# A change to a kernel

A Trainium2 kernel in Tile. Each change is traced through the code before it is run; then its result is given, and at the end why.

## The inputs

The reference program's inputs, by name, type and shape:

~~~text
x: float32 [4096, 256]
adj: float32 [4096, 4096]
L0_gnn_W: float32 [256, 256]
L0_gnn_b: float32 [256]
L0_gnn_a: float32 [8, 64]
L1_gnn_weight: float32 [256, 256]
L1_gnn_bias: float32 [256]
L2_gnn_W1: float32 [64, 256]
L2_gnn_W2: float32 [64, 64]
L2_gnn_W3: float32 [64, 256]
L2_gnn_U1: float32 [2, 256, 256]
L2_gnn_U2: float32 [2, 256, 256]
L2_gnn_ln_g: float32 [256]
L2_gnn_ln_b: float32 [256]
L3_gnn_W: float32 [512, 256]
L3_gnn_b: float32 [256]
~~~

## The kernel

This version passes the check below. Parts that the changes do not touch are left out, as marked.

~~~python
import math
from contextlib import ExitStack
import concourse.bass as bass
import concourse.tile as tile
from concourse import mybir
from concourse._compat import with_exitstack
# ... lines 7 to 12 stand in the diff
AX = mybir.AxisListType
PSUM = bass.MemoryType.PSUM
DRAM = bass.MemoryType.DRAM
P = 128
EPS = 1e-5
TOP_P = 0.9
BIG = 2.0 ** 100
LOG_LIFT = 0.6418538861723947
LEAST_BITS = 0x38000000
FREE_BITS = 27
QUANTILE = (0.000390757, -0.00995808, 0.0915907, -0.0693084, -4.75469)
# ... lines 24 to 26 left out
def row_broadcast(v, n):
    return bass.AP(tensor=v.tensor, offset=v.offset, ap=[[0, P], [1, n]])
class Net:
    def __init__(self, ctx, tc, args, out):
        self.ctx, self.tc, self.nc, self.out = ctx, tc, tc.nc, out
        self.__dict__.update(args)
        self.N, self.D = self.x.shape
        self.NB = self.N // P
        assert self.D == 256 and self.N % 1024 == 0 and self.N <= 4096
        self.rows = lambda a: a.rearrange("(b p) d -> p b d", p=P)
    def constants(self):
        nc = self.nc
        pool = self.ctx.enter_context(self.tc.tile_pool(name="const", bufs=1))
        self.ident = pool.tile([P, P], F32, name="ident")
        make_identity(nc, self.ident)
        self.eps = pool.tile([P, 1], F32, name="eps")
        nc.vector.memset(self.eps, EPS)
        self.deg = pool.tile([P, self.NB], F32, name="deg")
        self.X = pool.tile([P, self.NB, self.D], F32, name="X")
    def layernorm(self, pool, dst, src, gain=None, bias=None):
        nc = self.nc
        n = src.shape[1]
        stats = pool.tile([P, n, nc.vector.BN_STATS_DIM], F32, name="ln_stats")
        mv = pool.tile([P, n, nc.vector.BN_AGGR_DIM], F32, name="ln_mv")
        rstd = pool.tile([P, n], F32, name="ln_rstd")
        for q in range(n):
            nc.vector.bn_stats(stats[:, q, :], src[:, q, :])
            nc.vector.bn_aggr(mv[:, q, :], stats[:, q, :])
        std = pool.tile([P, n], F32, name="ln_std")
        nc.scalar.activation(std, mv[:, :, 1], AF.Sqrt, bias=self.eps)
        nc.vector.reciprocal(rstd, std)
        for q in range(n):
            nc.vector.tensor_scalar(dst[:, q, :], src[:, q, :], mv[:, q, 0:1], rstd[:, q:q + 1],
                                    op0=ALU.subtract, op1=ALU.mult)
            if gain is not None:
                nc.vector.tensor_mul(dst[:, q, :], dst[:, q, :], gain)
                nc.vector.tensor_add(dst[:, q, :], dst[:, q, :], bias)
    def transposed(self, psum, pool, src, name, bufs=2, out=None):
        nc = self.nc
        n = src.shape[1]
        if out is None:
            out = pool.tile([P, 2, n * P], F32, name=name, bufs=bufs)
        for c in range(2):
            ps = psum.tile([P, 512], F32, name="ps_tp")
            for q in range(n):
                nc.tensor.transpose(ps[:, q * P:(q + 1) * P], src[:, q, c * P:(c + 1) * P], self.ident)
            nc.scalar.copy(out[:, c, :], ps[:, :n * P])
        return out
    def load_w(self, pool, w, name):
        t = pool.tile([P, w.shape[0] // P, w.shape[1]], F32, name=name)
        self.nc.scalar.dma_start(t, w.rearrange("(c p) m -> p c m", p=P))
        return t
    def load_row(self, pool, v, name):
        n = v.shape[0]
# ... lines 81 to 94 stand in the diff
        C1 = C + 1
        IT = 512
        Q = IT // P
        G = min(8, NB)
        with ExitStack() as ctx:
            pool = ctx.enter_context(tc.tile_pool(name="l0", bufs=1))
            work = ctx.enter_context(tc.tile_pool(name="l0w", bufs=2))
            nfa = pool.tile([P, NB, H, C1], F32, name="nfa")
            lp = pool.tile([P, NB, H], F32, name="lp")
            lc = pool.tile([P, NB, H], F32, name="lc")
            lc02 = pool.tile([P, NB, H], F32, name="lc02")
            xr = self.rows(self.x)
            for g in range(NB // 4):
                nc.sync.dma_start(X[:, 4 * g:4 * g + 4, :], xr[:, 4 * g:4 * g + 4, :])
            with ExitStack() as pre:
                wp = pre.enter_context(tc.tile_pool(name="l0pre", bufs=1))
                ps = pre.enter_context(tc.tile_pool(name="l0ps", bufs=2, space=PSUM))
                w0 = self.load_w(wp, self.w0t, "w0")
                b0 = self.load_row(wp, self.b0, "b0")
                a_bc = wp.tile([P, 2, H, C], F32, name="a_bc")
                for s in range(2):
                    nc.scalar.dma_start(
                        a_bc[:, s],
                        bass.AP(tensor=self.a0.tensor, offset=self.a0.offset + s * C,
                                ap=[[0, P], [2 * C, H], [1, C]]))
                nc.vector.memset(nfa[:, :, :, C:C1].rearrange("p b h c -> p b (h c)"), 1.0)
                for g in range(NB // 4):
                    xT = self.transposed(ps, wp, X[:, 4 * g:4 * g + 4, :], "xT")
                    for q in range(4):
                        b = 4 * g + q
                        pn = ps.tile([P, 512], F32, name="ps_nf")
                        for c in range(2):
                            nc.tensor.matmul(pn[:, :D], xT[:, c, q * P:(q + 1) * P], w0[:, c, :],
                                             start=(c == 0), stop=(c == 1))
                        nf = nfa[:, b, :, 0:C]
                        nc.vector.tensor_add(nf, pn[:, :D].rearrange("p (h c) -> p h c", h=H),
                                             b0.rearrange("p (h c) -> p h c", h=H))
                        for s, dst in ((0, lp), (1, lc)):
                            prod = wp.tile([P, H, C], F32, name="prod", bufs=2)
                            nc.vector.tensor_mul(prod, nf, a_bc[:, s])
                            nc.vector.tensor_reduce(dst[:, b, :], prod, AX.X, ALU.add)
                nc.vector.tensor_scalar_mul(lc02.rearrange("p b h -> p (b h)"),
                                            lc.rearrange("p b h -> p (b h)"), 0.2)
            penp = ctx.enter_context(tc.tile_pool(name="l0pen", bufs=6))
            ep = ctx.enter_context(tc.tile_pool(name="l0e", bufs=2))
            ps_bc = ctx.enter_context(tc.tile_pool(name="l0bc", bufs=2, space=PSUM))
            ps_o = ctx.enter_context(tc.tile_pool(name="l0o", bufs=2, space=PSUM))
            ps_t = ctx.enter_context(tc.tile_pool(name="l0t", bufs=1, space=PSUM))
            ps_z = ctx.enter_context(tc.tile_pool(name="l0z", bufs=1, space=PSUM))
            for it in range(self.N // IT):
                i0 = it * Q
                pens = []
                for g in range(NB // G):
                    t = penp.tile([P, G, IT], F32, name="pen")
                    for q in range(Q):
                        nc.sync.dma_start(t[:, :, q * P:(q + 1) * P],
                                          self.adjt[i0 + q, :, g * G:(g + 1) * G, :])
                    flat = t.rearrange("p g i -> p (g i)")
                    nc.vector.tensor_scalar(flat, flat, 0.0, -BIG, op0=ALU.is_equal, op1=ALU.mult)
                    pens.append(t)
                zs = work.tile([P, Q, H, C1], F32, name="zs", bufs=1)
                for q in range(Q):
                    pz = ps_z.tile([P, 512], F32, name="pz")
                    for jc in range(NB):
                        nc.tensor.matmul(pz[:, :H * C1], pens[jc // G][:, jc % G, q * P:(q + 1) * P],
# ... lines 160 to 165 stand in the diff
                def largest(h):
                    acc = work.tile([P, IT], F32, name="acc")
                    for jc in range(NB):
                        pen = pens[jc // G][:, jc % G, :]
                        if jc == 0:
                            nc.vector.tensor_scalar_add(acc, pen, lc[:, jc, h:h + 1])
                        else:
                            nc.vector.scalar_tensor_tensor(acc, pen, lc[:, jc, h:h + 1], acc,
                                                           op0=ALU.add, op1=ALU.max)
                    pt = ps_t.tile([P, 512], F32, name="pt")
                    for q in range(Q):
                        nc.tensor.transpose(pt[:, q * P:(q + 1) * P], acc[:, q * P:(q + 1) * P], self.ident)
                    m = work.tile([P, Q], F32, name="m")
                    nc.vector.tensor_reduce(m, pt.rearrange("p (q k) -> p q k", q=Q), AX.X, ALU.max)
                    lph = lp[:, i0:i0 + Q, h]
                    nc.vector.tensor_add(m, m, lph)
                    nc.vector.scalar_tensor_tensor(m, m, 0.2, m, op0=ALU.mult, op1=ALU.max)
                    nc.vector.tensor_max(m, m, hz)
                    parts = work.tile([P, 2, Q], F32, name="parts")
                    nc.vector.tensor_sub(parts[:, 0, :], lph, m)
                    nc.vector.scalar_tensor_tensor(parts[:, 1, :], lph, 0.2, m, op0=ALU.mult, op1=ALU.subtract)
                    e0 = work.tile([P, Q], F32, name="e0", bufs=3)
                    nc.vector.tensor_scalar(e0, m, -1.0, 0.0, op0=ALU.mult, op1=ALU.min)
                    nc.scalar.activation(e0, e0, AF.Exp)
                    bc = ps_bc.tile([P, 2, IT], F32, name="bc")
                    for s in range(2):
                        for q in range(Q):
                            nc.tensor.matmul(bc[:, s, q * P:(q + 1) * P],
                                             parts[:, s, q:q + 1].to_broadcast([P, P]), self.ident,
                                             start=True, stop=True)
                    return bc, e0
                def attend(h, bc, e0):
                    po = ps_o.tile([C1, IT], F32, name="po")
                    for g in range(NB // 2):
                        e1 = ep.tile([P, 2, IT], F32, name="e1", bufs=3)
                        e2 = ep.tile([P, 2, IT], F32, name="e2", bufs=2)
                        for k in range(2):
                            jc = 2 * g + k
                            nc.scalar.activation(e2[:, k, :], bc[:, 1, :], AF.Identity, bias=lc02[:, jc, h:h + 1])
                            nc.vector.scalar_tensor_tensor(e1[:, k, :], bc[:, 0, :], lc[:, jc, h:h + 1], e2[:, k, :],
                                                           op0=ALU.add, op1=ALU.max)
                        jc = 2 * g
                        pen = pens[jc // G][:, jc % G:jc % G + 2, :]
                        nc.vector.tensor_tensor(e1, e1, pen, ALU.min)
                        nc.scalar.activation(e1, e1, AF.Exp)
                        for k in range(2):
                            jc = 2 * g + k
                            nc.tensor.matmul(po, nfa[:, jc, h, :], e1[:, k, :],
                                             start=(jc == 0), stop=(jc == NB - 1))
                    oT = work.tile([C1, IT], F32, name="oT")
                    nc.scalar.copy(oT, po)
                    pt = ps_t.tile([P, 512], F32, name="pt")
                    for q in range(Q):
                        nc.tensor.transpose(pt[:, q * C1:(q + 1) * C1], oT[:, q * P:(q + 1) * P],
                                            self.ident[:C1, :C1])
                    o = work.tile([P, Q, C1], F32, name="o")
                    nc.vector.tensor_mul(o, zs[:, :, h, :], e0.unsqueeze(2).to_broadcast([P, Q, C1]))
                    nc.vector.tensor_add(o, o, pt[:, :Q * C1].rearrange("p (q c) -> p q c", q=Q))
                    r = work.tile([P, Q], F32, name="r")
                    nc.vector.reciprocal(r, o[:, :, C])
                    nc.vector.tensor_mul(y[:, :, h * C:(h + 1) * C], o[:, :, :C],
                                         r.unsqueeze(2).to_broadcast([P, Q, C]))
# ... lines 228 to 231 left out
                xs = X[:, i0:i0 + Q, :]
                nc.vector.tensor_add(xs, xs, y)
                self.layernorm(work, xs, xs)
    def layer1(self):
        nc, tc, NB, D, X = self.nc, self.tc, self.NB, self.D, self.X
        with ExitStack() as ctx:
            pool = ctx.enter_context(tc.tile_pool(name="l1", bufs=1))
            work = ctx.enter_context(tc.tile_pool(name="l1w", bufs=2))
            psum = ctx.enter_context(tc.tile_pool(name="l1ps", bufs=2, space=PSUM))
            w1 = self.load_w(pool, self.w1, "w1")
            bias = self.load_row(pool, self.b1, "bias1")
            diag = pool.tile([P, NB], F32, name="diag")
            with nc.allow_non_contiguous_dma(reason="the diagonal"):
                nc.scalar.dma_start(
# ... lines 246 to 253 stand in the diff
                    ps = psum.tile([P, 512], F32, name="ps_sup")
# ... lines 255 to 274 stand in the diff
        A = 64
        HALF = N // 2
        with ExitStack() as ctx:
            pool = ctx.enter_context(tc.tile_pool(name="l2", bufs=1))
            work = ctx.enter_context(tc.tile_pool(name="l2w", bufs=2))
            psum = ctx.enter_context(tc.tile_pool(name="l2ps", bufs=2, space=PSUM))
            ps1 = ctx.enter_context(tc.tile_pool(name="l2ps1", bufs=1, space=PSUM))
            dram = ctx.enter_context(tc.tile_pool(name="l2d", bufs=1, space=DRAM))
            w1 = self.load_w(pool, self.aw1t, "aw1")
            w3 = pool.tile([P, 2, 2, A], F32, name="aw3")
            w2 = pool.tile([A, 2, A], F32, name="aw2")
            for s in range(2):
                nc.scalar.dma_start(w3[:, :, s, :], self.aw3t.rearrange("(c p) m -> p c m", p=P))
                nc.scalar.dma_start(w2[:, s, :], self.aw2t)
            us = []
            for n in range(2):
                us.append([self.load_w(pool, self.u1t[n], f"u1_{n}"), self.load_w(pool, self.u2t[n], f"u2_{n}")])
            gain = self.load_row(pool, self.ln_g, "ln_g")
            lnb = self.load_row(pool, self.ln_b, "ln_b")
            rdeg = pool.tile([P, NB], F32, name="rdeg")
            nc.vector.tensor_scalar_add(rdeg, self.deg, 1.0)
            nc.vector.reciprocal(rdeg, rdeg)
            start = pool.tile([P, 2], I32, name="start")
            nc.vector.memset(start[:, 0:1], LEAST_BITS)
            nc.vector.memset(start[:, 1:2], LEAST_BITS | 1 << (FREE_BITS - 1))
# ... lines 300 to 307 stand in the diff
                nc.vector.memset(cs[:, i:i + 1], v)
            spread = pool.tile([P, NB], F32, name="spread")
            hvar = pool.tile([P, NB], F32, name="hvar")
            qsp = pool.tile([P, NB], F32, name="qsp")
            lnr = pool.tile([P, NB], F32, name="lnr")
            Zs = pool.tile([P, NB], F32, name="Zs")
            above = pool.tile([P, NB], F32, name="above")
            cuts = pool.tile([P, NB], F32, name="cuts")
            hids = pool.tile([P, NB], F32, name="hids")
            ties = pool.tile([P, NB], F32, name="ties")
            M = N // 256
# ... lines 319 to 326 stand in the diff
                ws = work.tile([P, 4096], F32, name="e", bufs=3)
# ... lines 328 to 339 stand in the diff
                    self.transposed(psum, work, src[:, 4 * g:4 * g + 4, :], None, out=xT)
                    pk = psum.tile([P, 512], F32, name="ps_tp")
                    for c in range(2):
# ... lines 343 to 360 stand in the diff
                    nc.sync.dma_start(qd[:, g * 512:(g + 1) * 512], qs[:, g * 512:(g + 1) * 512])
# ... lines 362 to 380 stand in the diff
                nc.scalar.activation(lnr, lnr, AF.Identity, scale=0.5, bias=cs[:, 0:1])
# ... lines 382 to 392 stand in the diff
                    pl = psum.tile([P, 2, 512], F32, name="ps_logit", bufs=2)
                    for s in range(2):
                        nc.tensor.matmul(pl[:, s, :], q[s * A:(s + 1) * A, :],
                                         kT[s * A:(s + 1) * A, c * 512:(c + 1) * 512], start=True, stop=True)
                    to = e2[:, :, c * 512:(c + 1) * 512]
                    if exp:
                        nc.scalar.activation(to, pl, AF.Exp, accum_out=exp["sums"][:, c:c + 1])
                    else:
                        nc.scalar.copy(to, pl)
            def small(name, n=1, bufs=2):
                return work.tile([P, n], F32, name=name, bufs=bufs)
            def fma(out, x, scale, bias, func=AF.Identity):
                nc.scalar.activation(out, x, func, scale=scale, bias=bias)
                return out
            def scores(b, above):
                q = work.tile([P, P], F32, name="q", bufs=2)
                nc.sync.dma_start(q, qd[:, b * P:(b + 1) * P])
                e = work.tile([P, N], F32, name="e", bufs=3)
                zp = small("zp", HALF // 512)
                product(q, e, sums=zp)
                Z = Zs[:, b:b + 1]
                nc.vector.tensor_reduce(Z, zp, AX.X, ALU.add)
                t = small("t")
                nc.scalar.activation(t, Z, AF.Ln, scale=(1 - TOP_P) / N)
                fma(t, t, -1.0, hvar[:, b:b + 1], AF.Relu)
                fma(t, t, -1.0, cs[:, 8:9], AF.Relu)
                u = small("u")
                fma(u, t, QUANTILE[0], cs[:, 2:3])
                for k in (3, 4):
                    fma(u, u, t, cs[:, k:k + 1])
                fma(u, u, t, qsp[:, b:b + 1])
                c1 = small("c1", bufs=3)
                nc.scalar.activation(c1, u, AF.Exp, scale=spread[:, b:b + 1])
                nc1 = small("nc1")
                nc.scalar.mul(nc1, c1, -1.0)
                ri = small("ri", bufs=3)
                nc.scalar.activation(u, u, AF.Square)
                fma(ri, u, 0.5, lnr[:, b:b + 1], AF.Exp)
                w = small("w", bufs=3)
                nc.scalar.mul(w, Z, ri)
                nc.scalar.mul(w, w, -TOP_P)
                far = small("far", bufs=3)
                few = small("few")
                fma(few, ri, above, cs[:, 6:7], AF.Relu)
                fma(few, few, 1e9, cs[:, 9:10])
                fma(far, ri, above, cs[:, 10:11], AF.Square)
                fma(far, far, 1.0, few)
                fs = small("fs", 4)
                for s in range(2):
                    for i, f in ((0, AF.Relu), (2, AF.Sign)):
                        ja = work.tile([P, HALF], BF16, name="ja", bufs=1)
                        nc.scalar.activation(ja, e[:, s * HALF:(s + 1) * HALF], f, bias=nc1,
                                             accum_out=fs[:, i + s:i + s + 1])
                S1 = small("S1", bufs=3)
                n1 = small("n1")
                fma(n1, fs[:, 2:3], 0.5, cs[:, 7:8])
                fma(n1, fs[:, 3:4], 0.5, n1)
                fma(S1, n1, c1, fs[:, 0:1])
                fma(S1, S1, 1.0, fs[:, 1:2])
                c2 = small("c2", bufs=3)
                fma(c2, c1, 1.0, w)
                fma(c2, S1, ri, c2)
                g1 = small("g1", bufs=3)
                fma(g1, Z, -TOP_P, S1)
                return e, b, c1, c2, S1, g1, ri, w, far
            def nucleus(e, b, c1, c2, S1, g1, ri, w, far, evals):
                Z = Zs[:, b:b + 1]
                thr = small("thr")
                nc.scalar.mul(thr, Z, TOP_P)
                def evaluate(name, c):
                    S = small(name)
                    junk = work.tile([P, N], BF16, name="v", bufs=1)
                    nc.vector.scalar_tensor_tensor(junk, e, c, e, op0=ALU.is_ge, op1=ALU.mult, accum_out=S)
                    return S
                def refined(k, S0, g0, c, ri):
                    ic, gw, sq = small(f"ic{k}"), small(f"gw{k}"), small(f"sq{k}")
                    nc.vector.reciprocal(ic, c)
                    nc.scalar.mul(gw, g0, ic)
                    nc.scalar.activation(sq, gw, AF.Square)
                    fma(sq, sq, 1.0, cs[:, 11:12])
                    nc.scalar.mul(sq, sq, ri)
# ... lines 474 to 487 left out
                if evals == 1:
                    c_w = small("c_w")
                    fma(c_w, c, 1.0, w)
                    S = evaluate("S2", c)
                    nc.vector.scalar_tensor_tensor(hi, S, ri, c_w, op0=ALU.mult, op1=ALU.add)
                    nc.vector.tensor_scalar(hi, hi, low, far, op0=ALU.max, op1=ALU.mult)
                else:
                    now = refined(2, S1, g1, c, ri)
                    S2 = evaluate("S2", c)
                    ri = now(S2)
# ... lines 498 to 503 left out
                    ri = now(S3)
# ... lines 505 to 509 left out
                for s in range(2):
                    v = work.tile([P, HALF], F32, name="v", bufs=1)
                    ec = e[:, s * HALF:(s + 1) * HALF]
                    nc.vector.scalar_tensor_tensor(v, ec, hi, ec, op0=ALU.is_lt, op1=ALU.mult,
                                                   accum_out=sb[:, s:s + 1])
# ... lines 515 to 561 left out
            def settled():
# ... lines 563 to 579 left out
                pt = psum.tile([P, 512], F32, name="ps_tp")
# ... lines 581 to 583 left out
                pt = psum.tile([P, 512], F32, name="ps_tp")
                nc.tensor.transpose(pt[:1, :NB], each, self.ident[:NB, :NB])
                row = work.tile([1, NB + 1], I32, name="row", bufs=1)
# ... lines 587 to 600 left out
            def exact_nucleus(e, Z):
                CH = 1024
                thr = work.tile([P, 1], F32, name="thr")
                nc.vector.tensor_scalar_mul(thr, Z, TOP_P)
                junk = work.tile([P, N], BF16, name="v", bufs=1)
                t, cand = start[:, 0:1], start[:, 1:2]
                for bit in range(FREE_BITS - 1, -1, -1):
                    S = work.tile([P, 1], F32, name="S")
                    nc.vector.scalar_tensor_tensor(junk, e, cand.bitcast(F32), e, op0=ALU.is_ge, op1=ALU.mult,
                                                   accum_out=S)
# ... lines 611 to 619 left out
                S = work.tile([P, 1], F32, name="S")
                nc.vector.scalar_tensor_tensor(junk, e, tf, e, op0=ALU.is_gt, op1=ALU.mult, accum_out=S)
# ... lines 622 to 626 left out
                sums = work.tile([P, N // CH], F32, name="sums")
                before = -1.0
                for c in range(N // CH):
                    ec = e[:, c * CH:(c + 1) * CH]
                    two = work.tile([P, 2, CH], F32, name="v", bufs=1)
                    eq, cnt = two[:, 0, :], two[:, 1, :]
                    nc.vector.tensor_scalar(eq, ec, tf, None, op0=ALU.is_equal)
                    nc.vector.tensor_tensor_scan(cnt, ones.to_broadcast([P, CH]), eq, before, op0=ALU.mult, op1=ALU.add)
                    last = work.tile([P, 1], F32, name="last")
                    nc.vector.tensor_copy(last, cnt[:, CH - 1:CH])
                    before = last
                    nc.vector.scalar_tensor_tensor(eq, cnt, lim[:, 0:1], eq, op0=ALU.is_ge, op1=ALU.mult)
                    nc.vector.scalar_tensor_tensor(ec, ec, tf, ec, op0=ALU.is_ge, op1=ALU.mult)
                    nc.vector.scalar_tensor_tensor(ec, eq, lim[:, 1:2], ec, op0=ALU.mult, op1=ALU.add,
                                                   accum_out=sums[:, c:c + 1])
                r = work.tile([P, 1], F32, name="r")
                nc.vector.tensor_reduce(r, sums, AX.X, ALU.add)
# ... lines 644 to 650 stand in the diff
                    for k in range(4):
                        jc = 4 * g + k
                        nc.tensor.transpose(pt[:, k * P:(k + 1) * P], e[:, jc * P:(jc + 1) * P], self.ident)
                    aT = work.tile([P, 512], F32, name="aT", bufs=2)
# ... lines 655 to 684 stand in the diff
                    if b + 2 < NB:
                        stage[b + 2] = scores(b + 2, ABOVE[step])
                    if b + 1 < NB:
                        rs[b + 1] = nucleus(*stage[b + 1], evals=1 + step)
# ... lines 689 to 719 stand in the diff
            pool = ctx.enter_context(tc.tile_pool(name="l3", bufs=1))
            work = ctx.enter_context(tc.tile_pool(name="l3w", bufs=2))
            psum = ctx.enter_context(tc.tile_pool(name="l3ps", bufs=2, space=PSUM))
            w = self.load_w(pool, self.w3, "w3")
            bias = self.load_row(pool, self.b3, "bias3")
            rdeg = pool.tile([P, NB], F32, name="rdeg3")
            nc.vector.tensor_scalar_max(rdeg, self.deg, 1.0)
            nc.vector.reciprocal(rdeg, rdeg)
# ... lines 728 to 736 stand in the diff
                for k, t in enumerate((xT, aT)):
                    for c in range(2):
                        nc.tensor.matmul(ph[:, :D], t[:, c, :], w[:, 2 * k + c, :],
                                         start=(k == 0 and c == 0), stop=(k == 1 and c == 1))
                h = work.tile([P, 1, D], F32, name="h")
                nc.vector.tensor_add(h[:, 0], ph[:, :D], bias)
                nc.vector.scalar_tensor_tensor(h[:, 0], h[:, 0], 0.0, X[:, b, :], op0=ALU.max, op1=ALU.add)
                y = work.tile([P, 1, D], F32, name="y")
                self.layernorm(work, y, h)
                nc.scalar.dma_start(out[:, b, :], y[:, 0])
@with_exitstack
# ... lines 748 to 754 stand in the diff
def kernel(**inputs):
    import numpy as np
    import concourse.bacc as bacc
    from concourse.bass_utils import run_bass_kernel_spmd
    get = {k: np.asarray(v) for k, v in inputs.items()}
    n, d = get["x"].shape
    nb = n // P
    laid = {
        "x": get["x"],
        "adjt": get["adj"].reshape(nb, P, nb, P).transpose(0, 3, 2, 1),
# ... lines 765 to 772 left out
        "u1t": get["L2_gnn_U1"].transpose(0, 2, 1),
        "u2t": get["L2_gnn_U2"].transpose(0, 2, 1),
        "ln_g": get["L2_gnn_ln_g"],
        "ln_b": get["L2_gnn_ln_b"],
        "w3": get["L3_gnn_W"],
# ... lines 778 to 790 left out
~~~

## The check

Each version is built for the chip and then run in the instruction-level simulator with its race detector on. The run must end, and the outputs must be finite and agree with the reference within bounds. A version can fail by a data race, a semaphore race, a deadlock, NaN or inf, wrong values, a read of memory that it has not written, or a refusal by the build. The simulator fills memory that was never written with NaN and refuses most reads of bytes that still belong to an earlier tile. Tile gives a tile its slot at its first write; tiles of one tag take their slots in the order in which the code first writes them, while other ready work may be reordered; a deadlock over slots is found when the kernel is built.

## Change 1, to the kernel above

~~~diff
--- before.py
+++ after.py
@@ -7,6 +7,7 @@
 from concourse.masks import make_identity
 F32 = mybir.dt.float32
 I32 = mybir.dt.int32
+F32R = mybir.dt.float32r
 BF16 = mybir.dt.bfloat16
 AF = mybir.ActivationFunctionType
 ALU = mybir.AluOpType
@@ -81,14 +82,26 @@
         t = pool.tile([P, n], F32, name=name)
         self.nc.scalar.dma_start(t, row_broadcast(v, n))
         return t
+    def split(self, dst, src):
+        self.nc.scalar.copy(dst[:, 0, :], src)
+        self.nc.vector.tensor_sub(dst[:, 1, :], src, dst[:, 0, :].bitcast(F32))
+    def open_split(self):
+        pool = self.ctx.enter_context(self.tc.tile_pool(name="split", bufs=1))
+        self.XD = pool.tile([P, self.NB, 2, self.D], F32R, name="XD")
+    def adj_copy(self):
+        pool = self.ctx.enter_context(self.tc.tile_pool(name="adjs", bufs=1, space=DRAM))
+        self.adjs = pool.tile([self.NB, P, self.NB, P], F32, name="adjs")
+        for b in range(self.NB):
+            self.nc.gpsimd.dma_start(self.adjs[b], self.adjt[b])
     def adj_product(self, pool, ps, b, rhs, bufs=5, G=8):
         nc = self.nc
         for g in range(self.NB // G):
-            a = pool.tile([P, G, P], F32, name="adj_piece", bufs=bufs)
-            nc.sync.dma_start(a, self.adjt[bass.ds(b, 1), :, g * G:(g + 1) * G, :].rearrange("o p g i -> (o p) g i"))
+            a = pool.tile([P, G, P], F32R, name="adj_piece", bufs=bufs)
+            nc.sync.dma_start(a.bitcast(F32), self.adjs[bass.ds(b, 1), :, g * G:(g + 1) * G, :].rearrange("o p g i -> (o p) g i"))
             for k in range(G):
                 jc = g * G + k
-                nc.tensor.matmul(ps, a[:, k, :], rhs(jc), start=(jc == 0), stop=(jc == self.NB - 1))
+                nc.tensor.matmul(ps, a[:, k, :], rhs(jc).rearrange("p s d -> p (s d)"),
+                                 start=(jc == 0), stop=(jc == self.NB - 1))
     def layer0(self):
         nc, tc, NB, D, X = self.nc, self.tc, self.NB, self.D, self.X
         H, C = 8, 32
@@ -160,6 +173,8 @@
                                          nfa[:, jc].rearrange("p h c -> p (h c)"),
                                          start=(jc == 0), stop=(jc == NB - 1))
                     nc.scalar.mul(zs[:, q].rearrange("p h c -> p (h c)"), pz[:, :H * C1], -1.0 / BIG)
+                nc.vector.tensor_scalar(self.deg[:, i0:i0 + Q], zs[:, :, 0, C], -1.0, float(self.N),
+                                        op0=ALU.mult, op1=ALU.add)
                 hz = work.tile([P, Q], F32, name="hz")
                 nc.vector.tensor_scalar(hz, zs[:, :, 0, C], 0.0, -BIG, op0=ALU.is_equal, op1=ALU.mult)
                 y = work.tile([P, Q, D], F32, name="y", bufs=1)
@@ -246,8 +261,9 @@
                     diag,
                     bass.AP(tensor=self.adjt.tensor, offset=self.adjt.offset,
                             ap=[[NB * P + 1, P], [P * NB * P + P, NB]]))
-            sup = pool.tile([P, NB, D + 1], F32, name="sup")
-            nc.vector.memset(sup[:, :, D], 1.0)
+            dg = pool.tile([P, NB], F32R, name="dg")
+            nc.vector.tensor_copy(dg, diag)
+            XD = self.XD
             for g in range(NB // 4):
                 xT = self.transposed(psum, work, X[:, 4 * g:4 * g + 4, :], "xT")
                 for q in range(4):
@@ -255,20 +271,21 @@
                     for c in range(2):
                         nc.tensor.matmul(ps[:, :D], xT[:, c, q * P:(q + 1) * P], w1[:, c, :],
                                          start=(c == 0), stop=(c == 1))
-                    nc.vector.tensor_copy(sup[:, 4 * g + q, :D], ps[:, :D])
+                    self.split(XD[:, 4 * g + q], ps[:, :D])
             pd = psum.tile([P, 512], F32, name="ps_sup")
             for jc in range(NB):
-                nc.tensor.matmul(pd[:, :D], diag[:, jc:jc + 1].to_broadcast([P, P]), sup[:, jc, :D],
+                nc.tensor.matmul(pd, dg[:, jc:jc + 1].to_broadcast([P, P]), XD[:, jc].rearrange("p s d -> p (s d)"),
                                  start=(jc == 0), stop=(jc == NB - 1))
             row = pool.tile([P, D], F32, name="row1")
             nc.vector.tensor_add(row, pd[:, :D], bias)
+            nc.vector.tensor_add(row, row, pd[:, D:])
             for b in range(NB):
                 ps = psum.tile([P, 512], F32, name="ps_adj")
-                self.adj_product(work, ps[:, :D + 1], b, lambda jc: sup[:, jc, :])
-                nc.scalar.copy(self.deg[:, b:b + 1], ps[:, D:D + 1])
+                self.adj_product(work, ps, b, lambda jc: XD[:, jc])
                 xb = X[:, b:b + 1, :]
                 nc.gpsimd.tensor_add(xb[:, 0], xb[:, 0], row)
                 nc.vector.tensor_add(xb[:, 0], xb[:, 0], ps[:, :D])
+                nc.vector.tensor_add(xb[:, 0], xb[:, 0], ps[:, D:])
                 self.layernorm(work, xb, xb)
     def layer2(self):
         nc, tc, NB, D, X, N = self.nc, self.tc, self.NB, self.D, self.X, self.N
@@ -300,8 +317,6 @@
             ones = pool.tile([P, 1], F32, name="ones")
             nc.vector.memset(ones, 1.0)
             kT = pool.tile([P, HALF], F32, name="kT")
-            Xf1 = pool.tile([P, NB, D], F32, name="Xf1")
-            Xa1 = pool.tile([P, NB, D], F32, name="Xa1")
             consts = [math.log(math.sqrt(2 * math.pi) / N), *QUANTILE, -FEW, 0.5 * N, 14.0, 0.75, 0.5, 400.0]
             cs = pool.tile([P, len(consts)], F32, name="cs")
             for i, v in enumerate(consts):
@@ -319,8 +334,14 @@
             tin = pool.tile([P, NB, M], F32, name="tin")
             tto = pool.tile([P, NB, M], BF16, name="tto")
             qd = dram.tile([P, N], F32, name="qd")
-            xd = dram.tile([P, NB, D], F32, name="xd")
-            nc.scalar.dma_start(xd, X)
+            xd = dram.tile([NB, P, 2, D], F32, name="xd")
+            xad = dram.tile([NB, P, D], F32, name="xad")
+            xfd = dram.tile([NB, P, 2, D], F32, name="xfd")
+            xo = dram.tile([NB, P, D], F32, name="xo")
+            XD = self.XD
+            for b in range(NB):
+                self.split(XD[:, b], X[:, b, :])
+                nc.scalar.dma_start(xd[b, :, 0, :], X[:, b, :])
             def at(b):
                 return bass.ds(b, 1)
             def keys(src):
@@ -328,12 +349,13 @@
                 kr = ws[:, 0:NB * (A + 1)].rearrange("p (b m) -> p b m", m=A + 1)
                 o = NB * (A + 1)
                 q1 = ws[:A, o:o + 512]
-                mom = ws[:A, o + 512:o + 512 + A + 1]
-                prod = ws[:A, 0:512]
-                id2 = ws[:A, o + 1624:o + 1752].rearrange("p (s m) -> p s m", s=2)
+                mom = ws[:A, o + 512:o + 641]
+                id2 = ws[:A, o + 648:o + 776].rearrange("p (s m) -> p s m", s=2)
+                xT = ws[:, o + 776:o + 1800].rearrange("p (c m) -> p c m", c=2)
+                qg = work.tile([P, 4096], F32, name="e", bufs=3)
                 for s in range(2):
                     nc.vector.tensor_copy(id2[:, s, :], self.ident[:A, :A])
-                xT = ws[:, o + 600:o + 1624].rearrange("p (c m) -> p c m", c=2)
+                nc.vector.tensor_copy(mom[:, :A], self.ident[:A, :A])
                 nc.vector.memset(kr[:, :, A:A + 1], 1.0)
                 qs = work.tile([P, N], F32, name="e", bufs=3)
                 for g in range(NB // 4):
@@ -343,18 +365,18 @@
                         nc.tensor.matmul(pk, w3[:, c].rearrange("p s m -> p (s m)"), xT[:, c, :],
                                          start=(c == 0), stop=(c == 1))
                     s, where = divmod(g * 512, HALF)
-                    nc.vector.tensor_copy(kT[s * A:(s + 1) * A, where:where + 512], pk[s * A:(s + 1) * A, :])
-                    pr = psum.tile([P, 512], F32, name="ps_tp")
-                    for q in range(4):
-                        for c in range(2):
-                            nc.tensor.matmul(pr[:, q * A:(q + 1) * A], xT[:, c, q * P:(q + 1) * P], w3[:, c, 0, :],
-                                             start=(c == 0), stop=(c == 1))
-                    nc.vector.tensor_copy(kr[:, 4 * g:4 * g + 4, :A],
-                                          pr[:, :4 * A].rearrange("p (q m) -> p q m", q=4))
+                    half = slice(s * A, (s + 1) * A)
+                    nc.vector.tensor_copy(kT[half, where:where + 512], pk[half, :])
                     pq = psum.tile([P, 512], F32, name="ps_tp")
                     for c in range(2):
                         nc.tensor.matmul(pq[:A], w1[:, c, :], xT[:, c, :], start=(c == 0), stop=(c == 1))
                     nc.scalar.copy(q1, pq[:A])
+                    pr = psum.tile([P, 512], F32, name="ps_tp")
+                    for q in range(4):
+                        nc.tensor.transpose(pr[:, q * A:(q + 1) * A], kT[half, where + q * P:where + (q + 1) * P],
+                                            self.ident[half, half])
+                    nc.vector.tensor_copy(kr[:, 4 * g:4 * g + 4, :A],
+                                          pr[:, :4 * A].rearrange("p (q m) -> p q m", q=4))
                     pq = psum.tile([P, 512], F32, name="ps_tp")
                     nc.tensor.matmul(pq, w2.rearrange("p s m -> p (s m)"), q1, start=True, stop=True)
                     nc.scalar.copy(qs[:, g * 512:(g + 1) * 512], pq)
@@ -362,19 +384,18 @@
                 pm = ps1.tile([P, 512], F32, name="ps_a")
                 for b in range(NB):
                     nc.tensor.matmul(pm[:A, :A + 1], kr[:, b, :A], kr[:, b, :], start=(b == 0), stop=(b == NB - 1))
-                nc.vector.tensor_scalar_mul(mom, pm[:A, :A + 1], 1.0 / N)
-                pst = ps1.tile([P, 512], F32, name="ps_r")
-                for g in range(NB // 4):
+                nc.vector.tensor_scalar_mul(mom[:, A:], pm[:A, :A + 1], 1.0 / N)
+                mean = work.tile([P, NB], F32, name="mean", bufs=1)
+                for b in range(NB):
                     pg = psum.tile([P, 512], F32, name="ps_tp")
-                    nc.tensor.matmul(pg[:A], mom[:, :A], qs[:A, g * 512:(g + 1) * 512], start=True, stop=True)
-                    nc.vector.tensor_mul(prod, pg[:A], qs[:A, g * 512:(g + 1) * 512])
-                    for q in range(4):
-                        b = 4 * g + q
-                        nc.tensor.matmul(pst[:, b:b + 1], prod[:, q * P:(q + 1) * P], ones[:A], start=True, stop=True)
-                        nc.tensor.matmul(pst[:, NB + b:NB + b + 1], qs[:A, b * P:(b + 1) * P], mom[:, A:A + 1],
-                                         start=True, stop=True)
-                nc.scalar.activation(hvar, pst[:, NB:2 * NB], AF.Square)
-                nc.vector.tensor_sub(hvar, pst[:, 0:NB], hvar)
+                    nc.tensor.matmul(pg[:, :2 * A + 1], qs[:A, b * P:(b + 1) * P], mom, start=True, stop=True)
+                    g = qg[:, b % 8 * 256:b % 8 * 256 + 2 * A + 1]
+                    nc.scalar.copy(g, pg[:, :2 * A + 1])
+                    nc.vector.tensor_copy(mean[:, b:b + 1], g[:, 2 * A:])
+                    nc.vector.scalar_tensor_tensor(g[:, :A], g[:, :A], 1.0, g[:, A:2 * A], op0=ALU.mult, op1=ALU.mult,
+                                                   accum_out=hvar[:, b:b + 1])
+                nc.vector.tensor_mul(mean, mean, mean)
+                nc.vector.tensor_sub(hvar, hvar, mean)
                 nc.vector.tensor_scalar_max(hvar, hvar, 1e-6)
                 nc.scalar.activation(lnr, hvar, AF.Ln)
                 nc.scalar.activation(spread, lnr, AF.Exp, scale=0.5)
@@ -382,11 +403,10 @@
                 nc.vector.tensor_scalar(hvar, hvar, 0.5, -0.7, op0=ALU.mult, op1=ALU.add)
                 nc.vector.tensor_scalar_add(qsp, spread, QUANTILE[-1])
                 pc = psum.tile([P, 512], F32, name="ps_tp")
-                nc.tensor.matmul(pc[:, 0:1], id2.rearrange("p s m -> p (s m)"), mom[:, A:A + 1],
-                                 start=True, stop=True)
-                mean = work.tile([P, 1], F32, name="mean")
-                nc.vector.tensor_copy(mean, pc[:, 0:1])
-                nc.vector.tensor_scalar(kT, kT, mean, None, op0=ALU.subtract)
+                nc.tensor.matmul(pc[:, 0:1], id2.rearrange("p s m -> p (s m)"), mom[:, 2 * A:], start=True, stop=True)
+                off = work.tile([P, 1], F32, name="off")
+                nc.vector.tensor_copy(off, pc[:, 0:1])
+                nc.vector.tensor_scalar(kT, kT, off, None, op0=ALU.subtract)
             def product(q, out, **exp):
                 e2 = out.rearrange("p (s n) -> p s n", s=2)
                 for c in range(HALF // 512):
@@ -644,7 +664,7 @@
                 nc.vector.scalar_tensor_tensor(r, Z, 1e-12, r, op0=ALU.mult, op1=ALU.max)
                 nc.vector.reciprocal(r, r)
                 return r
-            def attention(dst, src, e, r):
+            def attention(dst, e, r):
                 pa = ps1.tile([P, 512], F32, name="ps_a")
                 for g in range(NB // 4):
                     pt = psum.tile([P, 512], F32, name="ps_tp")
@@ -655,30 +675,45 @@
                     nc.scalar.copy(aT, pt)
                     for k in range(4):
                         jc = 4 * g + k
-                        nc.tensor.matmul(pa[:, :D], aT[:, k * P:(k + 1) * P], src[:, jc, :],
+                        nc.tensor.matmul(pa[:, :D], aT[:, k * P:(k + 1) * P], X[:, jc, :],
                                          start=(jc == 0), stop=(jc == NB - 1))
                 nc.scalar.mul(dst, pa[:, :D], r)
-            def diffuse(dst, src, b):
+            def diffuse(dst, b):
                 pr = ps1.tile([P, 512], F32, name="ps_r")
-                self.adj_product(work, pr[:, :D], b, lambda jc: src[:, jc, :], bufs=5, G=4)
-                nc.vector.tensor_add(dst, pr[:, :D], src[:, at(b), :].rearrange("p b d -> p (b d)"))
+                self.adj_product(work, pr, b, lambda jc: XD[:, jc], bufs=5, G=4)
+                own = XD[:, at(b)].rearrange("p o s d -> p (o s) d").bitcast(F32)
+                nc.vector.tensor_add(dst, own[:, 0], own[:, 1])
+                nc.vector.tensor_add(dst, dst, pr[:, :D])
+                nc.vector.tensor_add(dst, dst, pr[:, D:])
                 nc.scalar.mul(dst, dst, rdeg[:, at(b)])
-            def finish(b, xb, f1, a1, two):
+            def terms(dst, src, step, two):
                 pz = ps1.tile([P, 512], F32, name="ps_r")
-                terms = [(f1, us[0][0]), (a1, us[0][1]), (two[:, 0:1, :], us[1][0]), (two[:, 1:2, :], us[1][1])]
-                for i, (x, u) in enumerate(terms):
-                    xT = self.transposed(psum, work, x, "xT")
+                for i in range(2):
+                    xT = self.transposed(psum, work, two[:, i:i + 1, :], "xT")
                     for c in range(2):
-                        nc.tensor.matmul(pz[:, :D], xT[:, c, :], u[:, c, :],
-                                         start=(i == 0 and c == 0), stop=(i == 3 and c == 1))
-                h = work.tile([P, 1, D], F32, name="h", bufs=1)
-                nc.vector.tensor_add(h[:, 0], xb[:, 0], pz[:, :D])
-                self.layernorm(work, h, h, gain, lnb)
-                nc.vector.tensor_add(h[:, 0], h[:, 0], xb[:, 0])
-                self.layernorm(work, X[:, at(b), :], h)
+                        nc.tensor.matmul(pz[:, :D], xT[:, c, :], us[step][i][:, c, :],
+                                         start=(i == 0 and c == 0), stop=(i == 1 and c == 1))
+                nc.vector.tensor_add(dst, src, pz[:, :D])
+            def close(step, b, two):
+                xb = work.tile([P, 2, D], F32, name="xb", bufs=1)
+                nc.scalar.dma_start(xb, xd[at(b)].rearrange("o p s d -> (o p) s d"))
+                h = work.tile([P, 1, D], F32, name="h", bufs=2)
+                if step == 0:
+                    nc.scalar.dma_start(xad[at(b)].rearrange("o p d -> (o p) d"), two[:, 1, :])
+                    terms(h[:, 0], xb[:, 0], step, two)
+                    nc.scalar.dma_start(xd[at(b), :, 1, :].rearrange("o p d -> (o p) d"), h[:, 0])
+                else:
+                    terms(h[:, 0], xb[:, 1], step, two)
+                    self.layernorm(work, h, h, gain, lnb)
+                    nc.vector.tensor_add(h[:, 0], h[:, 0], xb[:, 0])
+                    self.layernorm(work, h, h)
+                    nc.scalar.dma_start(xo[at(b)].rearrange("o p d -> (o p) d"), h[:, 0])
             for step in range(2):
-                sf, sa = (X, X) if step == 0 else (Xf1, Xa1)
-                keys(sa)
+                if step == 1:
+                    nc.sync.dma_start(X, xad.rearrange("b p d -> p b d"))
+                keys(X)
+                if step == 1:
+                    nc.sync.dma_start(XD.bitcast(F32), xfd.rearrange("b p s d -> p b s d"))
                 stage = {0: scores(0, ABOVE[step])}
                 rs = {}
                 for b in range(-1, NB):
@@ -689,31 +724,28 @@
                     if b < 0:
                         continue
                     e = stage.pop(b)[0]
+                    two = work.tile([P, 2, D], F32, name="two", bufs=1)
+                    diffuse(two[:, 0, :], b)
                     if step == 0:
-                        diffuse(Xf1[:, b, :], sf, b)
-                        attention(Xa1[:, b, :], sa, e, rs.pop(b))
-                    else:
-                        two = work.tile([P, 2, D], F32, name="two", bufs=1)
-                        diffuse(two[:, 0, :], sf, b)
-                        attention(two[:, 1, :], sa, e, rs.pop(b))
-                        finish(b, X[:, b:b + 1, :], Xf1[:, b:b + 1, :], Xa1[:, b:b + 1, :], two)
+                        part = work.tile([P, 2, D], F32R, name="part", bufs=1)
+                        self.split(part, two[:, 0, :])
+                        nc.scalar.dma_start(xfd[b], part.bitcast(F32))
+                    attention(two[:, 1, :], e, rs.pop(b))
+                    close(step, b, two)
                 row = settled()
                 with tc.If(nc.values_load(row[:, NB:], min_val=0, max_val=1) == 0):
                     with tc.For_i(0, NB, 1) as b:
                         with tc.If(nc.values_load(row[:, at(b)], min_val=0, max_val=1) == 0):
                             e, Z = exact_scores(b)
                             r = exact_nucleus(e, Z)
-                            if step == 0:
-                                attention(Xa1[:, at(b), :].rearrange("p b d -> p (b d)"), sa, e, r)
-                            else:
-                                two = work.tile([P, 2, D], F32, name="two", bufs=1)
-                                diffuse(two[:, 0, :], sf, b)
-                                attention(two[:, 1, :], sa, e, r)
-                                xs = work.tile([P, 3, D], F32, name="v", bufs=1)
-                                nc.sync.dma_start(xs[:, 0:1, :], xd[:, at(b), :])
-                                nc.vector.tensor_copy(xs[:, 1:2, :], Xf1[:, at(b), :])
-                                nc.vector.tensor_copy(xs[:, 2:3, :], Xa1[:, at(b), :])
-                                finish(b, xs[:, 0:1, :], xs[:, 1:2, :], xs[:, 2:3, :], two)
+                            two = work.tile([P, 2, D], F32, name="two", bufs=1)
+                            diffuse(two[:, 0, :], b)
+                            attention(two[:, 1, :], e, r)
+                            close(step, b, two)
+            for b in range(0, NB, 4):
+                nc.sync.dma_start(X[:, b:b + 4, :], xo[b:b + 4].rearrange("b p d -> p b d"))
+                for k in range(4):
+                    self.split(XD[:, b + k], X[:, b + k, :])
     def layer3(self):
         nc, tc, NB, D, X = self.nc, self.tc, self.NB, self.D, self.X
         with ExitStack() as ctx:
@@ -728,9 +760,11 @@
             out = self.rows(self.out)
             for b in range(NB):
                 ps = psum.tile([P, 512], F32, name="ps_adj")
-                self.adj_product(work, ps[:, :D], b, lambda jc: X[:, jc, :])
+                self.adj_product(work, ps, b, lambda jc: self.XD[:, jc])
                 agg = work.tile([P, 1, D], F32, name="agg")
                 nc.scalar.mul(agg[:, 0], ps[:, :D], rdeg[:, b:b + 1])
+                nc.vector.scalar_tensor_tensor(agg[:, 0], ps[:, D:], rdeg[:, b:b + 1], agg[:, 0],
+                                               op0=ALU.mult, op1=ALU.add)
                 xT = self.transposed(psum, work, X[:, b:b + 1, :], "xT")
                 aT = self.transposed(psum, work, agg, "aT")
                 ph = psum.tile([P, 512], F32, name="ps_h")
@@ -748,7 +782,9 @@
 def tile_adj_resnorm(ctx: ExitStack, tc: tile.TileContext, args, out: bass.AP):
     net = Net(ctx, tc, args, out)
     net.constants()
+    net.adj_copy()
     net.layer0()
+    net.open_split()
     net.layer1()
     net.layer2()
     net.layer3()
~~~

### Trace

1. Inventory, in the diff's order.
 - Imports: `F32R`.
 - Helpers: `split`; `open_split` (`XD`, [P, NB, 2, 256] F32R); `adj_copy` (DRAM `adjs`); `adj_product` reads `adjs`, with 512 moving columns.
 - Layer 0: `deg` comes from `zs`.
 - Layer 1: `sup` leaves; `dg` and `XD` enter; `ps` is used at full width.
 - Layer 2 storage: `Xf1`, `Xa1` leave; DRAM `xd`, `xad`, `xfd`, `xo` enter.
 - `keys`: `ws` is laid out anew; a third "e" tile `qg`; transposes replace matmuls; `mean` and `off`.
 - `attention`, `diffuse`, `terms`, `close`: `two`, `part`, `xb`, two buffers of `h`, reloads of `X` and `XD`.
 - Layer 3 reads `XD`. The main function opens the two new pools.

2. Helpers. `nc.scalar.copy(dst[:, 0, :], src)` writes the high half as F32R, and `tensor_sub` writes the remainder. In layer 1 the source is PSUM `ps[:, :D]`: ScalarE and VectorE may both read PSUM, and `tensor_sub` has only one PSUM input. The two reads share a bank; Tile serializes two engines on one bank, so no collision follows. `adj_product` emits 512 fp32 outputs, 2048 bytes, exactly one bank. `a.bitcast(F32)` keeps the DMA free of a cast, as a sync-issued DMA must be.

3. `adjs`: who writes it? `self.nc.gpsimd.dma_start(self.adjs[b], self.adjt[b])` for b = 0..NB-1, each [P, NB, P], before layer 0. The reads use `bass.ds(b, 1)` of the same DRAM tile, so the dependency is tracked. Closed.

4. `deg`. Column C of `zs` is the sum of `pens` (−BIG where adj is 0) times 1, scaled by −1/BIG, hence the count of zeros. `-1.0` and `float(self.N)` turn it into N − zeros, the degree for a 0/1 matrix. All NB columns are written as `i0` runs 0, 4, .. NB−4. Closed.

5. Layer 1. `pd` is [P, 512], and the low and high parts are added from `pd[:, :D]` and `pd[:, D:]`. The write `XD[:, 4 * g + q]` covers every block before the `pd` loop reads it. GpSimd's add touches `xb` and `row`, both SBUF. Closed.

6. `keys`, with NB = 32: o = 2080; q1 is 2080..2592, mom 2592..2721, id2 2728..2856, xT 2856..3880, all under 4096 and disjoint. `ws`, `qg` and `qs` take the three "e" slots. Does an older "e" hold one? At the start of each step every `stage` entry of the step before is popped and read, so no cycle appears.

7. The transposes read `kT[half, ...]` with `self.ident[half, half]`: 64 input partitions at 0 or 64, output [128, 64]. All four into one `pr` have the same `half`, so different row tiles do not meet in that bank. The product `pg` has 2A+1 = 129 columns from mom = [identity | moment | mean]: g[:, :A] is q, g[:, A:2A] is the moment product, column 128 the mean term. `qg` slices are 129 wide at a 256 pitch, b % 8 up to 7, ending at 1921. `hvar` gets each column by `accum_out`. Closed.

8. PSUM in layer 2: `ps_tp` 2 banks, `ps_logit` 2 × 2 banks, `ps_a` and `ps_r` 1 each: 8. `terms` and `diffuse` both use `ps_r`, one after the other. Fits exactly.

9. SBUF in layer 2 at N = 4096, the largest admitted size and the one the `ws` tile of 4096 suits. Bytes per partition:
 - const: ident 512, eps 32, deg 128, X 32768 = 33440. `XD`: 32·2·256·4 = 65536. Together 98976.
 - "l2": aw1 512, aw3 1024, aw2 512, four U 8192, gain and bias 2048, kT 8192, ten [P, 32] tiles 1280, tin 2048, tto 1024, start, ones and cs 128 = 24960. Running total 123936.
 - "l2w": e 49152, xT 2048, adj_piece 5 × 2048 = 10240, v 8192, ja 4096, aT 4096, q 1024, two 2048, part 2048, xb 2048, h 2 × 1024 = 2048: 87040. Running total 210976.
 
 The Trainium skill's SBUF page gives 224 KiB active less 16 KiB of descriptor scratch, about 208 KiB = 212992. That leaves 2016.

10. Do the small tiles fit in 2016? `mean` 128, `off` 64 and `row` 160 leave 1664, which is 52 slots at the 32-byte padding. Printed slots: zp, t, u, nc1, few, fs, n1 at two each are 14; c1, ri, w, far, S1, c2, g1 at three are 21; thr, S2, c_w, ic2, gw2, sq2, S, sums, last, r at two are 20; the four layernorm tags at two are 8. That is 63 slots, 2016 bytes, already 352 too many, and lines such as 498 to 509 and 515 to 561 are left out and can only add.

11. Does the passing code agree with this count? There `Xf1` and `Xa1` took the 65536 that `XD` takes now; `part`, `xb` and one `h` were absent and `mean` was 64. Its total is 213344 − 2048 − 2048 − 1024 − 128 = 208096, which fits with 4896 for unseen tags. The addition of 5248 exceeds that slack. The limit is "about" 208 KiB, so the margin of the finding is narrow but on the wrong side.

12. `close` at step 0: `nc.scalar.dma_start(xb, xd[at(b)]...)` reads both halves [P, 2, D]. Who wrote half 1? The setup writes only `xd[b, :, 0, :]`; the store to `xd[at(b), :, 1, :]` comes after the load in the same call. So for b = 0 at step 0 the load takes 128 × 256 never-written floats. `terms` uses only `xb[:, 0]`, so NaN does not reach an output, but the read itself is one of unwritten memory.

13. Remaining. `xad` and `xfd` are written for all b before step 1 loads them; `xo` for all b before the final load. In the exact path `xb` half 0 is still the original x, so a redo is sound. Layer 3 reads the `XD` split after the final `xo` load. These close.

14. Two faults stand. The space total exceeds the limit while the kernel is being built, so it would be met first; its uncertainty is the narrow margin and the size tested. Should it fit after all, the first `close` reads unwritten DRAM. The forecast is a refusal by the build for lack of SBUF in layer 2, with the unwritten read as the second candidate.

Verdict before the run: the build refuses it (chance of passing: 13 in 100).

### Result

The version was refused by the build.

~~~text
ValueError: Not enough space for pool "l2w" with 90.71875 kb per partition, max_allocated=0 in MemoryType.SB. There was 86.8125 kb per partition left
  Pool allocated at kernel.py:296
  line 824, in kernel: tile_adj_resnorm(tc, args, out)
~~~

## Trying a fix

Steps 9 to 11 found it: "l2w" asks 92896 bytes against 88896 left, 4000 too many, set off by `part`, `xb`, and the second `h`. Two fewer `adj_piece` slots in `diffuse` return 4096 without touching the split data. Step 12's unwritten half is mended too.

~~~diff
--- before.py
+++ after.py
@@ -681,5 +681,5 @@
             def diffuse(dst, b):
                 pr = ps1.tile([P, 512], F32, name="ps_r")
-                self.adj_product(work, pr, b, lambda jc: XD[:, jc], bufs=5, G=4)
+                self.adj_product(work, pr, b, lambda jc: XD[:, jc], bufs=3, G=4)
                 own = XD[:, at(b)].rearrange("p o s d -> p (o s) d").bitcast(F32)
                 nc.vector.tensor_add(dst, own[:, 0], own[:, 1])
@@ -697,5 +697,5 @@
             def close(step, b, two):
                 xb = work.tile([P, 2, D], F32, name="xb", bufs=1)
-                nc.scalar.dma_start(xb, xd[at(b)].rearrange("o p s d -> (o p) s d"))
+                nc.scalar.dma_start(xb[:, :step + 1, :], xd[at(b), :, :step + 1, :].rearrange("o p s d -> (o p) s d"))
                 h = work.tile([P, 1, D], F32, name="h", bufs=2)
                 if step == 0:
~~~

The pool falls to 88800 bytes, 96 under the space left. Each `adj_piece` is freed after its own four matmuls, so three slots form no cycle. At step 0 only the written half of `xd` is loaded; step 1 loads both after every block's store. The margin is thin but the total is fixed at build. What remains is a hidden fault in the F32R operands, the dynamic slices or left-out lines. Chance of passing: 77 in 100.

The patched version passed the check.

The run confirms that the patched "l2w" fits and that three `adj_piece` slots work; on a chip it was not run. The patch cures the shortage. It keeps the whole change and gives up two pieces of load-ahead in `diffuse`. No run tested the `xb` line alone, so the pass does not prove that this load would have failed. Layers 1 and 3 keep five slots in pools of their own.

## Why change 1 failed

The rule is the message's: a pool must fit in the bytes that the pools placed before it leave. `XD`, 65536 bytes, only takes the place of `Xf1` and `Xa1`. The growth of "l2w" is 5248 bytes with the 128 for `mean` beside `off`; with the rest unchanged, the passing kernel had 1248 spare, and that protected it.

For `xb` the rule is the check's: memory is read only after it is written. The passing kernel had no second half of `xd` to load.

On a chip. The build refuses this version, so no program exists and nothing reaches a chip.

The trace in hindsight. The forecast was right, and by the real cause. Steps 9 to 11 decided it: a lower bound for "l2w" of 89408 bytes and a total 352 too large. Step 1 lists `xd` among the DRAM tiles that enter, though the passing kernel already had an `xd`, of another shape; nothing rests on that.

The message's need is 3488 bytes above that lower bound; the printed lines do not show where they lie, and step 10 allowed for more in the left-out lines. The space left is 160 bytes below a count of 89056; what makes the difference the printed code does not settle. The doubt of step 11 about a limit of "about" 208 KiB is settled as a refusal.

The second fault, the load of unwritten `xd` half 1 in step 12, was never reached by a run. The patched version does not have it: `xb[:, :step + 1, :]` loads only the written half at step 0.

To carry over. When a change swaps large tiles for one of equal size, add up the small tiles and extra buffers it brings along: here 5248 bytes in "l2w" against 1248 spare decided the build.
